# A change to a kernel

A Trainium2 kernel in raw Bass. Each change is traced through the code before it is run; then its result is given, and at the end why.

## The inputs

From the reference program:

~~~python
kernel_name = 'mk_xattn_ffn_d4_seqx_r8_f13c59'
~~~

The reference program's inputs, by name, type and shape:

~~~text
x: float32 [8, 256, 128]
ctx_1024: float32 [8, 256, 128]
mask_BxS2_ik0: int32 [8, 256]
mask_BxS2_bk0: bool [8, 256]
L0_xattn_W_Q: float32 [16, 128, 8]
L0_xattn_W_K: float32 [16, 128, 8]
L0_xattn_W_V: float32 [16, 128, 8]
L0_xattn_g_w: float32 [128, 128]
L0_xattn_g_b: float32 [128]
L0_xattn_out_w: float32 [128, 128]
L0_xattn_out_b: float32 [128]
L0_ffn_router_w: float32 [8, 128]
L0_ffn_router_b: float32 [8]
L0_ffn_w1: float32 [8, 512, 128]
L0_ffn_b1: float32 [8, 512]
L0_ffn_w2: float32 [8, 128, 512]
L0_ffn_b2: float32 [8, 128]
L1_xattn_w_cq: float32 [128]
L1_xattn_b_cq: float32 []
L1_xattn_w_c: float32 [128]
L1_xattn_b_c: float32 []
L1_xattn_w_q: float32 [128]
L1_xattn_b_q: float32 []
L1_xattn_W_l: float32 [128, 512]
L1_xattn_b_l: float32 [128]
L1_ffn_Wr: float32 [128, 8]
L1_ffn_Wu: float32 [7, 128, 512]
L1_ffn_Wg: float32 [7, 128, 512]
L1_ffn_Wd: float32 [7, 512, 128]
L1_ffn_Wu_s: float32 [128, 512]
L1_ffn_Wg_s: float32 [128, 512]
L1_ffn_Wd_s: float32 [512, 128]
L2_xattn_Wq: float32 [128, 128]
L2_xattn_bq: float32 [128]
L2_xattn_Wk: float32 [128, 128]
L2_xattn_bk: float32 [128]
L2_xattn_Wv: float32 [128, 128]
L2_xattn_bv: float32 [128]
L2_xattn_Wo: float32 [128, 128]
L2_xattn_bo: float32 [128]
L2_ffn_w1: float32 [512, 128]
L2_ffn_conv_w: float32 [512, 1, 3]
L2_ffn_conv_b: float32 [512]
L2_ffn_w2: float32 [128, 512]
L3_xattn_ln_x_w: float32 [128]
L3_xattn_ln_x_b: float32 [128]
L3_xattn_ln_l_w: float32 [128]
L3_xattn_ln_l_b: float32 [128]
L3_xattn_Wq: float32 [128, 512]
L3_xattn_Wkv: float32 [128, 1024]
L3_xattn_q_scale: float32 [64]
L3_xattn_k_scale: float32 [64]
L3_xattn_Wo: float32 [512, 128]
L3_xattn_ln_o_w: float32 [128]
L3_xattn_ln_o_b: float32 [128]
L3_ffn_router_w0: float32 [128, 32]
L3_ffn_wg0: float32 [32, 128, 64]
L3_ffn_wu0: float32 [32, 128, 64]
L3_ffn_wd0: float32 [32, 64, 128]
L3_ffn_router_w1: float32 [128, 32]
L3_ffn_wg1: float32 [32, 128, 64]
L3_ffn_wu1: float32 [32, 128, 64]
L3_ffn_wd1: float32 [32, 64, 128]
~~~

## The kernel

This version passes the check below. Parts that the changes do not touch are left out, as marked.

~~~python
from contextlib import ExitStack
import numpy as np
import concourse.bass as bass
from concourse import mybir
F32, BF16, I32, U32, U8 = mybir.dt.float32, mybir.dt.bfloat16, mybir.dt.int32, mybir.dt.uint32, mybir.dt.uint8
R32 = mybir.dt.float32r
ALU = mybir.AluOpType
ACT = mybir.ActivationFunctionType
AX = mybir.AxisListType
P = 128
B, S, D = 8, 256, 128
TILES = B * S // P
GROUPS = 4
GT = TILES // GROUPS
GN = GT * P
# ... lines 16 to 22 stand in the diff
        self.eng, self.sem, self.n, self.waited, self.told = eng, sem, 0, {}, None
    def wait_ge(self, sem, n):
        if n > self.waited.get(sem.name, 0):
            self.waited[sem.name] = n
            self.eng.wait_ge(sem, n)
    def step(self):
        self.n += 1
        self.told = (self.sem, self.n)
        return self.sem, 1
    def tell(self, sem, n):
        self.told = (sem, n)
        return sem, 1
    def settle(self):
        if self.told:
            self.wait_ge(*self.told)
class Arena:
    def __init__(self, ap, words, split_view):
        self.slab, self.split_view, self.words, self.at = ap, split_view, words, 0
    def cut(self, shape, dt=F32):
# ... lines 42 to 57 left out
        self.index, self.ap, self.clear, self.full, self.read = index, ap, clear, full, read
class Banks:
    def __init__(self, aps, full, read):
        self.aps, self.sems, self.reads = aps, full, read
        self.fulls, self.uses, self.held, self.at, self.by = [0] * 8, [0] * 8, set(), 0, {}
# ... lines 63 to 74 left out
        self.by[key] = b
        return b
    def give(self, b):
        self.held.discard(b.index)
# ... lines 79 to 82 left out
        self.index, self.ap, self.before, self.read = index, ap, before, None
class Buffers:
    def __init__(self, aps):
        self.aps, self.last, self.held, self.at, self.by = aps, [None] * len(aps), set(), 0, {}
    def take(self, *key):
        n = len(self.aps)
        while self.at % n in self.held:
            self.at += 1
        i = self.at % n
        self.at += 1
        self.held.add(i)
        self.by[key] = self.last[i] = Use(i, self.aps[i], self.last[i])
    def give(self, use, read):
        use.read = read
        self.held.discard(use.index)
    def __call__(self, *key):
        return self.by[key]
def build(nc, ins, out):
    ctx = ExitStack()
    with ctx:
        sems = {}
        def sem(name):
            if name not in sems:
                sems[name] = ctx.enter_context(nc.semaphore(name))
            return sems[name]
        def sb(name, shape, dt=F32):
            t = ctx.enter_context(nc.sbuf_tensor(name, shape, dt))
            return t[tuple(slice(None) for _ in shape)]
        T, V, A, G, Y = nc.tensor, nc.vector, nc.scalar, nc.gpsimd, nc.sync
# ... lines 112 to 115 left out
        xn = sb("xn", [P, TILES, D])
        xnT = sb("xnT", [P, TILES * P])
        ctxt = sb("ctxt", [P, TILES, D])
        ctxT = sb("ctxT", [P, TILES * P])
        ident = sb("ident", [P, P])
        identb = sb("identb", [P, P], BF16)
        ones = sb("ones", [P, P])
# ... lines 123 to 129 left out
        banks = Banks([b[:, :] for b in psum], [sem(f"bank_full{i}") for i in range(8)],
                      [sem(f"bank_read{i}") for i in range(8)])
        SIZES = {"A": 12288, "B": 12288, "C": 4384, "D": 3072, "E": 3880, "G": 4072, "W": 2328}
        slab = {}
        for k, n in SIZES.items():
            with nc.sbuf_tensor("split" + k, [P, n], R32) as t:
                split_view = t[:, :]
            slab[k] = Arena(sb("slab" + k, [P, n]), n, split_view)
# ... lines 138 to 145 stand in the diff
        x_v = ins["x"].rearrange("b (u p) d -> p (b u) d", p=P)
        c_v = ins["ctx_1024"].rearrange("b (u p) d -> p (b u) d", p=P)
        out_v = out.rearrange("b (u p) d -> p (b u) d", p=P)
        UNITS = {"L0x": 4, "L0f": 4, "L1x": 8, "L1f": 2, "L2x": 8, "L2f": 8, "L3x": 8, "L3f": 4}
        def loaded(name, n):
            return sem("in_" + name), 16 * n
        def load(name, dst, src):
            Y.dma_start(dst, src).then_inc(sem("in_" + name), 16)
        def done(name, u):
            if name == "L3x":
                return sem("l3x_added"), u + 1
            if name in ROUTED:
                return sem(name + "_added"), u + 1
            return banks(name, u, "last").read
        def x_ready(name, tiles):
# ... lines 161 to 163 left out
            before = LAYERS[k - 1]
            return done(before, (tiles * UNITS[before] - 1) // TILES)
        def tile_cols(t):
            return slice(t * P, (t + 1) * P)
        def pick_row(k):
            return identb[:, k:k + 1].to_broadcast([P, P])
        def rsqrt(n):
            v, i, y, t = rsq_v[:, 0:n], rsq_i[:, 0:n], rsq_y[:, 0:n], rsq_t[:, 0:n]
            dve.settle()
            V.tensor_scalar(i, v.bitcast(I32), 1, None, ALU.logical_shift_right).then_inc(*dve.step())
# ... lines 174 to 198 left out
        def norm_dve(name, u, n):
            ts = slice(u * n, (u + 1) * n)
            dve.wait_ge(*x_ready(name, (u + 1) * n))
            normalise(x[:, ts, :], xn[:, ts, :], n, (sem(name + "_xn"), u + 1))
        def norm_pe(name, u, n):
            b = banks.take(name, u, "xT")
            pe.wait_ge(*b.clear)
            pe.wait_ge(sem(name + "_xn"), u + 1)
            for k in range(n):
                t = T.transpose(b.ap[:, tile_cols(k)], xn[:, u * n + k, :], ident)
            t.then_inc(b.full[0])
        def norm_act(name, u, n):
            b = banks(name, u, "xT")
            act.wait_ge(*b.full)
            A.activation(xnT[:, u * n * P:(u + 1) * n * P], b.ap[:, 0:n * P], ACT.Copy).then_inc(*act.tell(*b.read))
        def add_to_x(name, u, n):
            b = banks(name, u, "last")
            ts = slice(u * n, (u + 1) * n)
            dve.wait_ge(*b.full)
            V.tensor_tensor(x[:, ts, :], b.ap[:, 0:n * P].rearrange("p (t d) -> p t d", t=n), x[:, ts, :],
                            ALU.add).then_inc(*dve.tell(*b.read))
        def nothing(u, yields):
            for _ in range(yields):
                yield
        def retention():
            H, HD = 16, 8
# ... lines 225 to 496 left out
        def router_dve(name, u, E, kind, coef, tmp):
            logits, top, ex, ssum = tmp
            b = banks(name, u, "logits")
            R = len(coef)
# ... lines 501 to 530 left out
        def router_act(name, u, R, tmp):
            for r in range(R):
                act.wait_ge(sem(name + "_below"), u * R + r + 1)
                A.activation(tmp[2], tmp[2], ACT.Exp).then_inc(*act.tell(sem(name + "_exp"), u * R + r + 1))
        def router_scratch(cut, E):
            return cut([P, GT, E]), cut([P, GT, 8]), cut([P, GT, E]), cut([P, GT])
        def split_x(name, u, xs):
            src = xnT[:, u * GN:(u + 1) * GN]
            V.tensor_copy(xs[0], src).then_inc(*dve.step())
            dve.settle()
            V.tensor_tensor(xs[1], src, xs[0].bitcast(F32), ALU.subtract).then_inc(
                *dve.tell(sem(name + "_split"), u + 1))
        def mm_split(b, w_hi, w_lo, xs):
            T.matmul(b.ap, w_hi, xs[0], start=True, stop=False, skip_group_check=True)
            T.matmul(b.ap, w_lo, xs[0], start=False, stop=False, skip_group_check=True)
            T.matmul(b.ap, w_hi, xs[1], start=False, stop=True, skip_group_check=True).then_inc(b.full[0])
        def moe_gelu():
            E, F = 8, 512
            FB = F // P
            BLK = E * FB
# ... lines 551 to 722 left out
            def wide(self, a):
                return a.unsqueeze(2).to_broadcast([P, self.T, self.E])
# ... lines 725 to 821 left out
                pool.wait_ge(sem(self.name + "_cleared"), 32)
# ... lines 823 to 844 left out
        def moe_swiglu():
            E, F, NB = 8, 512, 14
            FB = F // P
            N = "L1f"
            TU = 2 * GT
# ... lines 850 to 868 left out
                def weights(b):
                    n = u * NB + b
                    if n >= 4:
                        sync.wait_ge(*banks(N, (n - 4) // NB, "y", (n - 4) % NB).full)
                    elif n == 0:
                        sync.wait_ge(*done("L0x", 3))
                    Y.dma_start(ring[n % 4].rearrange("p a f -> p (a f)"),
                                ins["e1_w"][bass.ds(experts[b], 1), :, :].rearrange("e p f -> (e p) f")).then_inc(
                        sem(f"l1f_weights{n % 4}"), 16)
# ... lines 878 to 885 left out
                def store(b):
                    n = u * NB + b
                    sync.wait_ge(*banks(N, u, "y", b).read)
                    Y.dma_start(made_rows[u][b * P:(b + 1) * P, :], yb[n % 3]).then_inc(sem(f"l1f_stored{n % 3}"), 16)
# ... lines 890 to 914 left out
                    pe.wait_ge(sem(N + "_xn"), u + 1)
# ... lines 916 to 953 left out
                def turn(b):
                    n = u * NB + b
                    k = banks.take(N, u, "bT", b)
                    pe.wait_ge(*k.clear)
                    pe.wait_ge(sem(f"l1f_rows{b // (NB // 2)}"), 16 * (u + 1))
                    T.transpose(k.ap[:, 0:P], rowsb[:, b, :], ident).then_inc(k.full[0])
# ... lines 960 to 1000 left out
                normalise(x[:, tiles, :], xn[:, tiles, :], TU, (sem(N + "_xn"), u + 1))
# ... lines 1002 to 1051 left out
                        *(dve.tell(sem(N + "_added"), u + 1) if t == TU - 1 else dve.step()))
# ... lines 1053 to 1118 left out
                    pool.wait_ge(sem(N + "_added"), u)
# ... lines 1120 to 1295 left out
            def on_pool(u):
                yield from nothing(u, 8)
            return in_sync, on_pe, on_dve, on_act, on_pool
        def attention16():
            H, HD, C = 16, 8, 4
# ... lines 1301 to 1545 left out
                def evict(c):
                    ob = banks(N, u, "o", c)
                    act.wait_ge(*ob.full)
                    if u and c == 0:
                        act.wait_ge(*banks(N, u - 1, "oT", 1).full)
                    A.activation(OT[:, c, :], ob.ap[:, 0:S], ACT.Copy).then_inc(*act.tell(*ob.read))
# ... lines 1552 to 1591 left out
        def bitnet():
            F = 512
            FB = F // P
# ... lines 1595 to 1771 left out
            def on_act(u):
# ... lines 1773 to 1781 left out
                A.activation(z["xiT"], b.ap[:, 0:UN], ACT.Copy).then_inc(*act.tell(*b.read))
                b = banks(N, u, "dq")
                act.wait_ge(*b.full)
                A.activation(z["dq"], b.ap[:, 0:UN], ACT.Copy).then_inc(*act.tell(*b.read))
                yield
                for k in range(FB):
                    act.wait_ge(*banks(N, u, "h", k).read)
                    act.wait_ge(*win)
# ... lines 1790 to 1792 left out
                    A.activation(sT[:, k, :], sT[:, k, :], ACT.Silu).then_inc(
# ... lines 1794 to 1796 left out
                for t in range(UT):
# ... lines 1798 to 1803 left out
                    elif u:
                        act.wait_ge(*banks(N, u - 1, "last").full)
                    A.activation(hiTs[t], b.ap.bitcast(BF16)[:, 0:F], ACT.Copy).then_inc(*act.tell(*b.read))
                    yield
                yield
# ... lines 1809 to 1831 stand in the diff
            HB = H * HD // P
            N = "L3x"
            slab["B"].at = slab["W"].at = 0
            cut = slab["B"].cut
            W = cut([P, 2048])
# ... lines 1837 to 1841 left out
            win = loaded("att8", 5)
# ... lines 1843 to 1854 left out
            rs = ce([P, 4])
# ... lines 1856 to 1864 left out
            def in_sync():
# ... lines 1866 to 1878 left out
            def on_pe(u):
                z = sets[u % 2]
                K, Q, Vv = z["K"], z["Q"], z["V"]
# ... lines 1882 to 2019 left out
                V.memset(sets[0]["V"], 1.0).then_inc(*dve.tell(sem("l3x_ones"), 1))
# ... lines 2021 to 2088 left out
                    V.memset(sets[1]["V"], 1.0).then_inc(*dve.tell(sem("l3x_ones"), 2))
# ... lines 2090 to 2125 left out
            def on_act(u):
                z = sets[u % 2]
                K, Q = z["K"], z["Q"]
# ... lines 2129 to 2176 left out
                for n in range(H):
                    half = n % 2
                    for e in range(2):
# ... lines 2180 to 2188 left out
                        else:
                            A.activation(p, b.ap, ACT.Exp).then_inc(*act.tell(*b.read))
# ... lines 2191 to 2193 left out
                for i in range(2):
                    b = banks(N, u, "attT", i)
                    act.wait_ge(*b.full)
                    A.activation(atts[i], b.ap, ACT.Copy).then_inc(*act.tell(*b.read))
# ... lines 2198 to 2201 left out
            def on_pool(u):
                yield from nothing(u, 11)
                pool.wait_ge(sem("l3x_roots"), u + 1)
                for n in range(3):
                    pool.wait_ge(*banks(N, u, "kn", n).read)
                    scale(pool, n, pool.tell(sem("l3x_scaled_pool"), 3 * u + n + 1))
                yield
# ... lines 2209 to 2378 stand in the diff
            active, order = [], []
            def vacant(name, slabs):
                return not any(uses[n] & set(slabs) and finished[n] < UNITS[n] for n in LAYERS[:LAYERS.index(name)])
# ... lines 2382 to 2398 left out
            while start() or active:
                active.sort(key=lambda a: LAYERS.index(a[1]))
                for entry in list(active):
                    unit, n, second, _, u = entry
# ... lines 2403 to 2435 left out
        def sync_program():
            load("const", ident, ins["c_ident"])
            made["L0x"][0]()
            for g in range(GROUPS):
                load(f"x{g}", x[:, g * GT:(g + 1) * GT, :], x_v[:, g * GT:(g + 1) * GT, :])
                load(f"ctx{g}", ctxT[:, g * GN:(g + 1) * GN], ins["ctxT"][:, g * GN:(g + 1) * GN])
            load("ctxt", ctxt, c_v)
            load("route", before.bitcast(mybir.dt.uint16), ins["c_before"])
# ... lines 2444 to 2454 stand in the diff
                Y.dma_start(out_v[:, g * GT:(g + 1) * GT, :], x[:, g * GT:(g + 1) * GT, :]).then_inc(sem("stored"), 16)
            sync.wait_ge(sem("stored"), 16 * GROUPS)
        pe.wait_ge(*loaded("const", 1))
        pe.wait_ge(sem("constants"), 2)
        order = tensor_program()
        V.memset(ones, 1.0).then_inc(*dve.tell(sem("constants"), 1))
        dve.wait_ge(*loaded("const", 1))
        V.tensor_copy(identb, ident).then_inc(*dve.step())
        V.memset(onesb, 1.0).then_inc(*dve.tell(sem("constants"), 2))
        G.memset(zeros, 0.0).then_inc(*pool.tell(sem("zeroed"), 1))
# ... lines 2465 to 2468 left out
def constants():
    c = {}
    c["c_ident"] = np.eye(P, dtype=np.float32)
    H, HD = 16, 8
    half = HD // 2
# ... lines 2474 to 2480 left out
    mid = np.arange(S) - S // 2
# ... lines 2482 to 2496 left out
    one = np.uint16(0x3F80)
    c["c_row9"] = (np.arange(P)[None] % 32 == 9) * one
# ... lines 2499 to 2505 stand in the diff
    f = dict(constants())
    f["x"], f["ctx_1024"] = n["x"], n["ctx_1024"]
    f["ctxT"] = n["ctx_1024"].reshape(B * S, D).T
# ... lines 2509 to 2513 left out
    wide = lambda w: np.concatenate([w, np.zeros((w.shape[0], P - w.shape[1]), w.dtype)], axis=1)
# ... lines 2515 to 2527 left out
    in32 = lambda a: np.concatenate([a.reshape(-1, 16, 8), np.zeros((a.size // D, 16, 24), np.float32)],
                                    axis=2).reshape(-1, 4, P)
# ... lines 2530 to 2532 left out
    cols = np.stack([in32(n["L2_xattn_b" + c])[0] for c in "qk"])
# ... lines 2534 to 2538 left out
    f["b_conv"] = np.concatenate([n["L2_ffn_conv_w"].reshape(4, P, 3), n["L2_ffn_conv_b"].reshape(4, P, 1)],
                                 axis=2).transpose(1, 0, 2)
    f["l3_w"] = np.concatenate([n["L3_xattn_Wq"], n["L3_xattn_Wkv"],
                                n["L3_xattn_Wo"].reshape(4, P, D).transpose(1, 0, 2).reshape(P, -1)], axis=1)
    two = lambda v: np.tile(v, 2)
    f["l3_cols"] = np.stack([n["L3_xattn_ln_x_w"], n["L3_xattn_ln_x_b"], n["L3_xattn_ln_l_w"], n["L3_xattn_ln_l_b"],
                             two(n["L3_xattn_q_scale"]), two(n["L3_xattn_k_scale"])], axis=1)
# ... lines 2546 to 2554 stand in the diff
    import concourse.bacc as bacc
    from concourse.bass_utils import run_bass_kernel_spmd
# ... lines 2557 to 2564 left out
~~~

## The check

Each version is built for the chip and then run in the instruction-level simulator with its race detector on. The run must end, and the outputs must be finite and agree with the reference within bounds. A version can fail by a data race, a semaphore race, a deadlock, NaN or inf, wrong values, a read of memory that it has not written, or a refusal by the build. The simulator fills memory that was never written with NaN and refuses most reads of bytes that still belong to an earlier tile.

## Change 1, to the kernel above

~~~diff
--- before.py
+++ after.py
@@ -16,7 +16,7 @@
 EPS = 1e-5
 ROUND = 1.5 * 2.0 ** 23
 NEG = -1e9
-ROUTED = ("L1f",)
+ROUTED = ("L1f", "L3f")
 LAYERS = ("L0x", "L0f", "L1x", "L1f", "L2x", "L2f", "L3x", "L3f")
 class Lane:
     def __init__(self, eng, sem):
@@ -138,8 +138,9 @@
         keep, keep3 = slab["G"].cut, slab["W"].cut
         zeros, onesb, before = keep([P, P]), keep([P, P], BF16), keep([P, P], BF16)
         order8, blocks8 = keep([P, 8]), keep([1, 32])
+        after_route = slab["G"].at
         routed_rows, routed_made = {}, {}
-        for name, blocks, used in (("L1f", 15, 14),):
+        for name, blocks, used in (("L1f", 15, 14), ("L3f", 48, 48)):
             for u in range(2):
                 routed_rows[name, u] = nc.dram_tensor(f"{name}_rows{u}", (blocks * P, D), F32, kind="Internal").ap()
                 routed_made[name, u] = nc.dram_tensor(f"{name}_made{u}", (used * P, D), F32, kind="Internal").ap()
@@ -1809,23 +1810,6 @@
             def on_pool(u):
                 yield from nothing(u, 17)
             return in_sync, on_pe, on_dve, on_act, on_pool
-        def split3(dst, src, tmp, tells):
-            hi, mid, lo = dst
-            a, c = tmp
-            dve.settle()
-            V.tensor_copy(a, src).then_inc(*dve.step())
-            dve.settle()
-            V.tensor_copy(hi, a).then_inc(*dve.step())
-            V.tensor_tensor(c, src, a, ALU.subtract).then_inc(*dve.step())
-            dve.settle()
-            V.tensor_copy(a, c).then_inc(*dve.step())
-            dve.settle()
-            V.tensor_copy(mid, a).then_inc(*dve.step())
-            V.tensor_tensor(c, c, a, ALU.subtract).then_inc(*dve.step())
-            dve.settle()
-            V.tensor_copy(a, c).then_inc(*dve.step())
-            dve.settle()
-            V.tensor_copy(lo, a).then_inc(*dve.tell(*tells))
         def attention8():
             H, HD, M = 8, 64, 2 * S
             KT4 = M // P
@@ -2209,170 +2193,400 @@
                 yield from nothing(u, 22)
             return in_sync, on_pe, on_dve, on_act, on_pool
         def moe_small():
-            E, PAIRS = 32, 32
+            E, K, BR, CHUNK = 32, 2, 64, 4
+            SEG, TWO = 2 * GT, 2 * E
+            MORE = 16
             N = "L3f"
+            ORDER = (0, 1, 8, 2, 3, 9, 4, 5, 10, 6, 7, 11)
+            STEPS_ = len(ORDER)
             slab["A"].at = 0
             cut = slab["A"].cut
-            wg, wu, wd = cut([P, 4096]), cut([P, 4096]), cut([P, PAIRS, D])
-            wr = keep3([P, P])
-            selb = keep3([P, 16, P], BF16)
+            wg, wu, wd = cut([P, 4096]), cut([P, 4096]), cut([P, E, D])
+            wr = keep3([P, TWO])
+            rowsb = [slab["W"].cut([P, CHUNK, P]) for _ in range(3)]
             win = loaded("moe3", 5)
-            slab["G"].at = 0
+            slab["G"].at = after_route
             cut = slab["G"].cut
-            coef = [cut([P, GT, E]) for _ in range(2)]
-            tmp = router_scratch(cut, E)
-            parts = cut([P, GT, 3 * E])
-            tA, tB = cut([P, GT, E], BF16), tmp[2]
-            cTs = [[cut([3 * E, GN], BF16) for _ in range(2)] for _ in range(2)]
-            hs = [cut([P, GN]) for _ in range(3)]
-            xs = cut([P, GN], R32), slab["W"].cut([P, GN], R32)
-            ws = [slab["D"].cut([P, 2, P], R32) for _ in range(2)]
+            tables = cut([P, 160])
+            order, low, high = tables[:, 0:E], tables[:, 32:96], tables[:, 96:160]
+            d, ex, vs = cut([P, SEG, E]), cut([P, SEG, E]), cut([P, 512])
+            v = vs[:, 0:256].rearrange("p (s e) -> p s e", e=E)
+            slot = vs[:, 256:512].rearrange("p (t e) -> p t e", e=TWO)
+            below = vs[0:1, 0:512].rearrange("p (j e) -> p j e", e=E)
+            chosen = [cut([P, SEG, E], BF16) for _ in range(K)]
+            sel = cut([P, GT + 1, TWO], BF16)
+            nb, end, start, delta = cut([P, TWO]), cut([P, TWO]), cut([P, TWO]), cut([P, TWO])
+            best, less, who = cut([P, SEG]), cut([P, SEG]), [cut([P, SEG]) for _ in range(K)]
+            total, second, block = cut([P, SEG]), cut([P, SEG]), cut([1, MORE])
+            where = cut([P, K, SEG])
+            to = [cut([P, K, SEG], I32) for _ in range(2)]
+            expert = [cut([1, 2 * MORE], I32) for _ in range(2)]
+            coef = [cut([P, K, SEG]) for _ in range(2)]
+            rowsT = [cut([P, CHUNK * P]) for _ in range(2)]
+            hs = [cut([P, CHUNK * BR]) for _ in range(2)]
+            ring = [slab["D"].cut([P, 256]) for _ in range(4)] + [xnT[:, 1024 + 256 * k:1280 + 256 * k] for k in range(4)]
+            ys = [xnT[:, 512:1024], ctxT[:, 1536:2048]]
+            got = ctxT[:, 0:1536].rearrange("p (n d) -> p n d", d=D)
+            seg = lambda a: a.unsqueeze(2).to_broadcast([P, SEG, E])
+            turned = xnT[:, 0:512]
+            by_tile = lambda a: a.rearrange("p (t two) e -> p t (two e)", two=2)
+            sent, made_rows = [routed_rows[N, u] for u in range(2)], [routed_made[N, u] for u in range(2)]
             def in_sync():
                 sync.wait_ge(*done("L2x", 7))
                 load("moe3", wr, ins["r3_w"])
-                load("moe3", selb.rearrange("p a b -> p (a b)").bitcast(mybir.dt.uint16), ins["c_sel96"])
                 load("moe3", wg, ins["e3_g"])
                 load("moe3", wu, ins["e3_u"])
                 load("moe3", wd.rearrange("p a d -> p (a d)"), ins["e3_d"])
-            def on_pe(g):
-                cT = cTs[g % 2]
-                yield from nothing(g, 3)
-                norm_pe(N, g, GT)
-                yield
-                router_pe(N, g, wr, None, win)
-                yield from nothing(g, 3)
+                sync.wait_ge(*done("L2f", 7))
+                load("moe3", tables, ins["c_moe3"])
+            def rows_of(i):
+                return slice(ORDER[i] * CHUNK * P, (ORDER[i] + 1) * CHUNK * P)
+            def before_of(u, i, n):
+                return divmod(u * STEPS_ + i - n, STEPS_)
+            def on_sync(u):
+                def rows(i):
+                    m = u * STEPS_ + i
+                    if m > 2:
+                        w, k = before_of(u, i, 3)
+                        sync.wait_ge(*banks(N, w, "r", k).full)
+                    Y.dma_start(rowsb[m % 3], sent[u % 2][rows_of(i), :].rearrange("(j p) d -> p j d", p=P)).then_inc(
+                        sem(f"l3f_rows{m % 3}"), 16)
+                def store(i):
+                    m = u * STEPS_ + i
+                    sync.wait_ge(*banks(N, u, "y", i).read)
+                    if i == 0 and u > 1:
+                        sync.wait_ge(sem(N + f"_fetched{u % 2}"), 16 * K * SEG * (u // 2))
+                    Y.dma_start(made_rows[u % 2][rows_of(i), :].rearrange("(j p) d -> p j d", p=P),
+                                ys[m % 2].rearrange("p (j d) -> p j d", d=D)).then_inc(sem(f"l3f_stored{m % 2}"), 16)
+                def weights(c):
+                    n = 4 * u + c
+                    if n:
+                        w, k = divmod(n - 1, 4)
+                        sync.wait_ge(*banks(N, w, "y", ORDER.index(8 + k)).full)
+                    for j in range(8):
+                        Y.dma_start(ring[j], ins["e3_w"][bass.ds(experts[8 * c + j], 1), :, :].rearrange(
+                            "e p f -> (e p) f")).then_inc(sem(f"l3f_weights{j}"), 16)
+                yield from nothing(u, 8)
+                sync.wait_ge(sem("l3f_expert"), u + 1)
+                experts = []
+                for k in range(0, 2 * MORE, 4):
+                    _, values = nc.values_load_multi_w_load_instructions(
+                        expert[u % 2][0:1, k:k + 4], engines=[mybir.EngineType.SP], min_val=0, max_val=TWO - 1,
+                        skip_runtime_bounds_check_because="a count of experts, held below their number on the chip")
+                    experts += list(values)
+                if u == 0:
+                    sync.wait_ge(*done("L2f", 7))
+                weights(0)
+                yield from nothing(u, 9)
+                sync.wait_ge(sem(f"{N}_sent{u % 2}"), 16 * K * SEG * (u // 2 + 1))
+                for i in range(3):
+                    rows(i)
+                yield
+                for i in range(STEPS_):
+                    if i > 1:
+                        store(i - 2)
+                    if 0 < i < STEPS_ - 2:
+                        rows(i + 2)
+                    if i > 3 and i % 3 == 1:
+                        weights(i // 3)
+                    yield
+                store(STEPS_ - 2)
+                yield
+                store(STEPS_ - 1)
+                yield
+                yield from nothing(u, 7)
+            def on_pe(u):
+                yield from nothing(u, 3)
+                b = banks.take(N, u, "xT")
+                pe.wait_ge(*b.clear)
+                pe.wait_ge(sem(N + "_xn"), u + 1)
+                for k in range(GT):
+                    t = T.transpose(b.ap[:, tile_cols(k)], xn[:, u * GT + k, :], ident)
+                t.then_inc(b.full[0])
+                yield
+                b = banks.take(N, u, "logits")
+                pe.wait_ge(*b.clear)
+                pe.wait_ge(*win)
+                pe.wait_ge(*banks(N, u, "xT").read)
+                for t in range(GT):
+                    m = T.matmul(b.ap[:, t * TWO:(t + 1) * TWO], turned[:, tile_cols(t)], wr, start=True, stop=True,
+                                 skip_group_check=True)
+                m.then_inc(b.full[0])
+                yield from nothing(u, 3)
+                b = banks.take(N, u, "count")
+                o = b.ap[:, 0:(GT + 1) * TWO].rearrange("p (t e) -> p t e", e=TWO)
+                pe.wait_ge(*b.clear)
+                pe.wait_ge(sem("l3f_chosen"), u + 1)
+                T.matmul(o, before, sel, start=True, stop=False, skip_group_check=True)
+                for k in range(1, GT + 1):
+                    m = T.matmul(o[:, k:GT + 1, :], onesb, sel[:, 0:GT + 1 - k, :], start=False, stop=k == GT,
+                                 skip_group_check=True)
+                m.then_inc(b.full[0])
+                yield
+                yield from nothing(u, 9)
+                def turn(i):
+                    m = u * STEPS_ + i
+                    b = banks.take(N, u, "r", i)
+                    pe.wait_ge(*b.clear)
+                    pe.wait_ge(sem(f"l3f_rows{m % 3}"), 16 * (m // 3 + 1))
+                    for j in range(CHUNK):
+                        t = T.transpose(b.ap[:, tile_cols(j)], rowsb[m % 3][:, j, :], ident)
+                    t.then_inc(b.full[0])
+                def weights_of(i, j, side):
+                    c, rs = ORDER[i], slice(64 * side, 64 * side + 64)
+                    if c < 8:
+                        p = CHUNK * c + j
+                        cols = slice((2 * p + side) * BR, (2 * p + side + 1) * BR)
+                        return wg[:, cols], wu[:, cols], wd[rs, p, :], win
+                    k = 2 * j + side
+                    return (ring[k][:, 0:64], ring[k][:, 64:128], ring[k][rs, 128:256],
+                            (sem(f"l3f_weights{k}"), 16 * (4 * u + c - 7)))
+                def up(i):
+                    m = u * STEPS_ + i
+                    b = banks.take(N, u, "gu", i)
+                    pe.wait_ge(*b.clear)
+                    pe.wait_ge(*banks(N, u, "r", i).read)
+                    for j in range(CHUNK):
+                        for k in range(2):
+                            for side in range(2):
+                                w = weights_of(i, j, side)
+                                pe.wait_ge(*w[3])
+                                t = T.matmul(b.ap[64 * side:64 * side + 64, (CHUNK * k + j) * BR:(CHUNK * k + j + 1) * BR],
+                                             w[k], rowsT[m % 2][:, (2 * j + side) * BR:(2 * j + side + 1) * BR],
+                                             start=j == 0 and k == 0, stop=True, skip_group_check=True)
+                    t.then_inc(b.full[0])
+                def down(i):
+                    m = u * STEPS_ + i
+                    b = banks.take(N, u, "y", i)
+                    pe.wait_ge(*b.clear)
+                    pe.wait_ge(*banks(N, u, "gu", i).read)
+                    for j in range(CHUNK):
+                        for side in range(2):
+                            rs = slice(64 * side, 64 * side + 64)
+                            t = T.matmul(b.ap[rs, tile_cols(j)], hs[m % 2][rs, j * BR:(j + 1) * BR],
+                                         weights_of(i, j, side)[2], start=j == 0, stop=True, skip_group_check=True)
+                    t.then_inc(b.full[0])
+                turn(0)
+                yield "next"
+                for i in range(STEPS_):
+                    if i + 1 < STEPS_:
+                        turn(i + 1)
+                    up(i)
+                    if i:
+                        down(i - 1)
+                    yield
+                down(STEPS_ - 1)
+                yield
+                yield from nothing(u, 8)
+            def choose(u):
+                b = banks(N, u, "logits")
+                lg = b.ap[:, 0:SEG * E].rearrange("p (s e) -> p s e", e=E)
+                rank = order.unsqueeze(1).to_broadcast([P, SEG, E])
+                dve.wait_ge(*b.full)
+                dve.settle()
+                V.reduce_max(best, lg, AX.X).then_inc(*dve.step())
+                dve.settle()
+                if u:
+                    dve.wait_ge(sem("l3f_exp"), 2 * u)
+                V.tensor_tensor(d, lg, seg(best), ALU.subtract).then_inc(*dve.tell(*b.read))
+                dve.settle()
+                V.scalar_tensor_tensor(v, d, 0.0, rank, ALU.is_ge, ALU.mult).then_inc(*dve.step())
+                dve.settle()
+                V.reduce_max(who[0], v, AX.X).then_inc(*dve.step())
+                dve.settle()
+                V.tensor_tensor(chosen[0], rank, seg(who[0]), ALU.is_equal).then_inc(*dve.step())
+                dve.settle()
+                dve.wait_ge(sem("l3f_exp"), 2 * u + 1)
+                V.scalar_tensor_tensor(d, chosen[0], -1e30, d, ALU.mult, ALU.add).then_inc(*dve.step())
+                dve.settle()
+                V.reduce_max(less, d, AX.X).then_inc(*dve.tell(sem("l3f_less"), u + 1))
+                dve.settle()
+                V.tensor_tensor(v, d, seg(less), ALU.subtract).then_inc(*dve.step())
+                dve.settle()
+                V.scalar_tensor_tensor(v, v, 0.0, rank, ALU.is_ge, ALU.mult).then_inc(*dve.step())
+                dve.settle()
+                V.reduce_max(who[1], v, AX.X).then_inc(*dve.step())
+                dve.settle()
+                V.tensor_tensor(chosen[1], rank, seg(who[1]), ALU.is_equal).then_inc(*dve.step())
+                dve.settle()
+                V.tensor_tensor(sel[:, 0:GT, :], by_tile(chosen[0]), by_tile(chosen[1]), ALU.add).then_inc(
+                    *dve.tell(sem("l3f_chosen"), u + 1))
+                dve.wait_ge(sem("l3f_exp"), 2 * u + 2)
+                V.reduce_sum(total, ex, AX.X).then_inc(*dve.step())
+                dve.settle()
+                V.reciprocal(total, total).then_inc(*dve.step())
+                dve.settle()
+                V.tensor_scalar(coef[u % 2][:, 0, :], total, 0.5, None, ALU.mult).then_inc(*dve.step())
+                dve.settle()
+                V.tensor_tensor(coef[u % 2][:, 1, :], coef[u % 2][:, 0, :], second, ALU.mult).then_inc(*dve.step())
+            def plan(u):
+                b = banks(N, u, "count")
+                o = b.ap[:, 0:(GT + 1) * TWO].rearrange("p (t e) -> p t e", e=TWO)
+                wide = lambda a: a.unsqueeze(1).to_broadcast([P, GT, TWO])
+                dve.wait_ge(*b.full)
+                V.tensor_scalar(nb, o[:, GT, :], 1.0 / BR, 31.5 / BR - 1.0, ALU.mult, ALU.add).then_inc(*dve.step())
+                dve.settle()
+                V.tensor_scalar(nb, nb, ROUND, ROUND, ALU.add, ALU.subtract).then_inc(*dve.step())
+                dve.settle()
+                V.tensor_scalar(nb, nb, 0.0, None, ALU.max).then_inc(*dve.step())
+                dve.settle()
                 for r in range(2):
-                    yield
-                    yield
-                    b = banks.take(N, g, "cT", r)
-                    pe.wait_ge(*b.clear)
-                    pe.wait_ge(sem("l3f_parts"), 2 * g + r + 1)
-                    for t in range(GT):
-                        m = T.transpose(b.ap[0:3 * E, tile_cols(t)], parts[:, t, :], ident)
-                    m.then_inc(b.full[0])
-                    yield
-                yield "next"
-                acc = None
-                def down(p):
-                    pe.wait_ge(*banks(N, g, "c", p).read)
-                    for t in range(GT):
-                        m = T.matmul(acc.ap[:, tile_cols(t)], hs[(g * PAIRS + p) % 3][:, tile_cols(t)], wd[:, p, :],
-                               start=p == 0 and t == 0, stop=p == PAIRS - 1, skip_group_check=True)
-                    m.then_inc(*((acc.full[0], 1) if p == PAIRS - 1 else (sem("l3f_down"), 1)))
-                pe.wait_ge(sem("L3f_split"), g + 1)
-                for p in range(PAIRS):
-                    if p == 0:
-                        acc = banks.take(N, g, "last", hold=True)
-                        pe.wait_ge(*acc.clear)
-                    bs = [banks.take(N, g, "g", p), banks.take(N, g, "u", p)]
-                    bc = banks.take(N, g, "c", p)
-                    for j, b in enumerate(bs):
-                        n = 2 * (g * PAIRS + p) + j
-                        pe.wait_ge(*b.clear)
-                        pe.wait_ge(sem("l3f_w"), n + 1)
-                        mm_split(b, ws[n % 2][:, 0, :], ws[n % 2][:, 1, :], xs)
-                    pe.wait_ge(*bc.clear)
-                    pe.wait_ge(*banks(N, g, "cT", p // 16).read)
-                    T.matmul(bc.ap, selb[0:3 * E, p % 16, :], cT[p // 16],
-                             start=True, stop=True, skip_group_check=True).then_inc(bc.full[0])
-                    if p > 1:
-                        down(p - 2)
-                    yield
-                down(PAIRS - 2)
-                down(PAIRS - 1)
-                banks.give(acc)
-                yield
-            def on_dve(g):
-                norm_dve(N, g, GT)
-                yield from nothing(g, 4)
-                if g == 0:
+                    g = slice(r * E, (r + 1) * E)
+                    V.tensor_tensor_scan(end[:, g], ones[:, 0:E], nb[:, g], 0.0, ALU.mult, ALU.add).then_inc(*dve.step())
+                dve.settle()
+                V.tensor_tensor(start, end, nb, ALU.subtract).then_inc(*dve.step())
+                dve.settle()
+                V.scalar_tensor_tensor(delta, start, float(BR), high, ALU.mult, ALU.add).then_inc(*dve.step())
+                dve.settle()
+                V.scalar_tensor_tensor(slot, o[:, 0:GT, :], BR - 0.5, wide(delta), ALU.is_ge, ALU.mult).then_inc(
+                    *dve.step())
+                dve.settle()
+                V.tensor_tensor(slot, slot, o[:, 0:GT, :], ALU.add).then_inc(*dve.tell(*b.read))
+                dve.settle()
+                V.tensor_tensor(slot, slot, wide(low), ALU.add).then_inc(*dve.step())
+                for k in range(K):
+                    dve.settle()
+                    V.tensor_tensor(by_tile(v), slot, by_tile(chosen[k]), ALU.mult).then_inc(*dve.step())
+                    dve.settle()
+                    V.reduce_sum(where[:, k, :], v, AX.X).then_inc(*dve.step())
+                dve.settle()
+                if u > 1:
+                    dve.wait_ge(*done(N, u - 2))
+                V.tensor_copy(to[u % 2], where).then_inc(*dve.tell(sem("l3f_to"), u + 1))
+                dve.settle()
+                for r in range(2):
+                    V.tensor_tensor(below, end[0:1, r * E:(r + 1) * E].unsqueeze(1).to_broadcast([1, MORE, E]),
+                                    blocks8[0:1, 0:MORE].unsqueeze(2).to_broadcast([1, MORE, E]),
+                                    ALU.is_le).then_inc(*dve.step())
+                    dve.settle()
+                    V.reduce_sum(block, below, AX.X).then_inc(*dve.step())
+                    dve.settle()
+                    V.tensor_scalar(expert[u % 2][0:1, r * MORE:(r + 1) * MORE], block, float(E - 1), float(r * E),
+                                    ALU.min, ALU.add).then_inc(
+                        *(dve.tell(sem("l3f_expert"), u + 1) if r else dve.step()))
+            def on_dve(u):
+                if u == 0:
                     dve.wait_ge(*done("L2f", 7))
-                if g:
-                    dve.wait_ge(*banks(N, g - 1, "cT", 1).full)
-                router_dve(N, g, E, "half", coef, tmp)
-                yield from nothing(g, 3)
-                for r in range(2):
-                    if r:
-                        dve.wait_ge(*banks(N, g, "cT", 0).full)
-                    split3([parts[:, :, j * E:(j + 1) * E] for j in range(3)], coef[r], (tA, tB),
-                           (sem("l3f_parts"), 2 * g + r + 1))
-                    yield
-                    yield
-                    yield
-                yield
-                dve.wait_ge(*banks(N, g, "xT").read)
-                if g:
-                    dve.wait_ge(*banks(N, g - 1, "u", PAIRS - 1).full)
-                split_x(N, g, xs)
-                for p in range(PAIRS):
-                    h = hs[(g * PAIRS + p) % 3]
-                    b = banks(N, g, "u", p)
+                    V.memset(sel, 0.0).then_inc(*dve.step())
+                norm_dve(N, u, GT)
+                yield from nothing(u, 4)
+                dve.wait_ge(*win)
+                choose(u)
+                yield from nothing(u, 3)
+                plan(u)
+                yield from nothing(u, 10)
+                yield
+                def evict(i):
+                    m = u * STEPS_ + i
+                    b = banks(N, u, "y", i)
                     dve.wait_ge(*b.full)
-                    dve.wait_ge(*banks(N, g, "g", p).read)
-                    V.tensor_tensor(h, b.ap, h, ALU.mult).then_inc(*dve.tell(*b.read))
-                    b = banks(N, g, "c", p)
-                    dve.wait_ge(*b.full)
-                    dve.settle()
-                    V.tensor_tensor(h, b.ap, h, ALU.mult).then_inc(*dve.tell(*b.read))
-                    yield
-                add_to_x(N, g, GT)
-                yield
-            def on_act(g):
-                yield from nothing(g, 3)
-                norm_act(N, g, GT)
-                yield
-                router_act(N, g, 2, tmp)
-                yield from nothing(g, 3)
-                for r in range(2):
-                    yield
-                    yield
-                    b = banks(N, g, "cT", r)
+                    if m > 1:
+                        dve.wait_ge(sem(f"l3f_stored{m % 2}"), 16 * (m // 2))
+                    V.tensor_copy(ys[m % 2], b.ap).then_inc(*dve.tell(*b.read))
+                for i in range(STEPS_):
+                    m = u * STEPS_ + i
+                    b = banks(N, u, "gu", i)
+                    dve.wait_ge(sem("l3f_silu"), m + 1)
+                    V.tensor_tensor(hs[m % 2], b.ap[:, 256:512], hs[m % 2], ALU.mult).then_inc(*dve.tell(*b.read))
+                    if i:
+                        evict(i - 1)
+                    yield
+                evict(STEPS_ - 1)
+                yield
+                yield from nothing(u, 6)
+                for t in range(GT):
+                    dve.wait_ge(sem(f"{N}_fetched{u % 2}"), 16 * K * (SEG * (u // 2) + 2 * t + 2))
+                    for k in range(4):
+                        n, g = u * GT + t, 2 * t + k // 2
+                        dve.settle()
+                        V.scalar_tensor_tensor(x[:, n, :], got[:, t % 3 * 4 + k, :], coef[u % 2][:, k % 2, g:g + 1],
+                                               x[:, n, :], ALU.mult, ALU.add).then_inc(
+                            *(dve.step() if k < 3 else dve.tell(sem("l3f_tile"), (GT - 1) * u + t + 1) if t < GT - 1 else
+                              dve.tell(sem(N + "_added"), u + 1)))
+                yield
+                yield
+            def on_act(u):
+                yield from nothing(u, 3)
+                b = banks(N, u, "xT")
+                act.wait_ge(*b.full)
+                if u == 0:
+                    act.wait_ge(*done("L2x", 7))
+                else:
+                    act.wait_ge(*banks(N, u - 1, "logits").full)
+                A.activation(turned, b.ap, ACT.Copy).then_inc(*act.tell(*b.read))
+                yield
+                act.wait_ge(*banks(N, u, "logits").read)
+                A.activation(ex, d, ACT.Exp).then_inc(*act.tell(sem("l3f_exp"), 2 * u + 1))
+                act.wait_ge(sem("l3f_less"), u + 1)
+                A.activation(second, less, ACT.Exp).then_inc(*act.tell(sem("l3f_exp"), 2 * u + 2))
+                yield from nothing(u, 4)
+                yield from nothing(u, 9)
+                def turned_rows(i):
+                    m = u * STEPS_ + i
+                    b = banks(N, u, "r", i)
                     act.wait_ge(*b.full)
-                    if g > 1:
-                        act.wait_ge(*banks(N, g - 2, "c", PAIRS - 1).full)
-                    A.activation(cTs[g % 2][r], b.ap[0:3 * E, :], ACT.Copy).then_inc(*act.tell(*b.read))
-                    yield
-                yield
-                for p in range(PAIRS):
-                    n = g * PAIRS + p
-                    b = banks(N, g, "g", p)
+                    if m > 1:
+                        w, k = before_of(u, i, 2)
+                        act.wait_ge(*banks(N, w, "gu", k).full)
+                    A.activation(rowsT[m % 2], b.ap, ACT.Copy).then_inc(*act.tell(*b.read))
+                turned_rows(0)
+                yield
+                for i in range(STEPS_):
+                    m = u * STEPS_ + i
+                    if i + 1 < STEPS_:
+                        turned_rows(i + 1)
+                    b = banks(N, u, "gu", i)
                     act.wait_ge(*b.full)
-                    if p >= 3:
-                        act.wait_ge(sem("l3f_down"), n - 2 - g)
-                    elif g:
-                        act.wait_ge(*banks(N, g - 1, "last").full)
-                    A.activation(hs[n % 3], b.ap, ACT.Silu).then_inc(*act.tell(*b.read))
-                    yield
-                yield
-            def on_pool(g):
-                def split_w(p, j):
-                    n = 2 * (g * PAIRS + p) + j
-                    w = ws[n % 2]
-                    src = (wg, wu)[j][:, tile_cols(p)]
-                    if n > 1:
-                        pool.wait_ge(*banks(N, (n // 2 - 1) // PAIRS, "gu"[j], (n // 2 - 1) % PAIRS).full)
-                    G.tensor_copy(w[:, 0, :], src).then_inc(*pool.step())
-                    pool.settle()
-                    G.tensor_tensor(w[:, 1, :], src, w[:, 0, :].bitcast(F32), ALU.subtract).then_inc(
-                        *pool.tell(sem("l3f_w"), n + 1))
-                yield from nothing(g, 14)
-                pool.wait_ge(*win)
-                if g == 0:
-                    pool.wait_ge(*done("L2f", 7))
-                split_w(0, 0)
-                split_w(0, 1)
-                for p in range(PAIRS):
-                    if p + 1 < PAIRS:
-                        split_w(p + 1, 0)
-                        split_w(p + 1, 1)
-                    yield
-                yield
-            return in_sync, on_pe, on_dve, on_act, on_pool
+                    if m > 1:
+                        w, k = before_of(u, i, 2)
+                        act.wait_ge(*banks(N, w, "y", k).full)
+                    A.activation(hs[m % 2], b.ap[:, 0:256], ACT.Silu).then_inc(*act.tell(sem("l3f_silu"), m + 1))
+                    yield
+                yield
+                yield from nothing(u, 8)
+            def on_pool(u):
+                yield from nothing(u, 8)
+                pool.wait_ge(sem("l3f_to"), u + 1)
+                if u == 0:
+                    pool.wait_ge(sem(N + "_cleared"), 32)
+                elif u > 1:
+                    for k in range(3):
+                        m = (u - 1) * STEPS_ - 1 - k
+                        pool.wait_ge(sem(f"l3f_rows{m % 3}"), 16 * (m // 3 + 1))
+                for t in range(GT):
+                    for k in range(4):
+                        G.indirect_dma_start(
+                            sent[u % 2], bass.IndirectOffsetOnAxis(
+                                ap=to[u % 2][:, k % 2, 2 * t + k // 2:2 * t + k // 2 + 1].bitcast(U32), axis=0),
+                            xn[:, u * GT + t, :], None).then_inc(sem(f"{N}_sent{u % 2}"), 16)
+                yield
+                yield from nothing(u, 9)
+                yield from nothing(u, STEPS_)
+                yield
+                yield
+                yield
+                yield
+                for k in range(2):
+                    m = (u + 1) * STEPS_ - 1 - k
+                    pool.wait_ge(sem(f"l3f_stored{m % 2}"), 16 * (m // 2 + 1))
+                if u:
+                    pool.wait_ge(*done(N, u - 1))
+                for t in range(GT):
+                    if t == 3:
+                        pool.wait_ge(sem("l3f_tile"), (GT - 1) * u + 1)
+                    for k in range(4):
+                        G.indirect_dma_start(
+                            got[:, t % 3 * 4 + k, :], None, made_rows[u % 2], bass.IndirectOffsetOnAxis(
+                                ap=to[u % 2][:, k % 2, 2 * t + k // 2:2 * t + k // 2 + 1].bitcast(U32),
+                                axis=0)).then_inc(sem(f"{N}_fetched{u % 2}"), 16)
+                yield
+                yield from nothing(u, 4)
+            return in_sync, on_pe, on_dve, on_act, on_pool, on_sync
         made = {"L0x": retention(), "L0f": moe_gelu(), "L1x": bidaf(), "L1f": moe_swiglu(), "L2x": attention16(),
                 "L2f": bitnet(), "L3x": attention8(), "L3f": moe_small()}
         SLABS = {"L0x": ("B", "CE", ""), "L0f": ("A", "DW", ""), "L1x": ("", "E", ""), "L1f": ("B", "CD", ""),
                  "L2x": ("AE", "AE", ""), "L2f": ("", "CD", ""), "L3x": ("BW", "E", "CD"), "L3f": ("A", "G", "")}
-        STEPS = {"L0x": 1, "L0f": 2, "L1x": 1, "L1f": 1, "L2x": 1, "L2f": 1, "L3x": 1, "L3f": .75}
+        STEPS = {"L0x": 1, "L0f": 2, "L1x": 1, "L1f": 1, "L2x": 1, "L2f": 1, "L3x": 1, "L3f": 1}
         def tensor_program():
             uses = {n: set("".join(SLABS[n])) | set("" if n[1] == "3" else "G") for n in LAYERS}
             started, finished, asked = dict.fromkeys(LAYERS, 0), dict.fromkeys(LAYERS, 0), []
@@ -2444,11 +2658,12 @@
             load("route", order8, ins["c_order"])
             load("route", blocks8, ins["c_blocks"])
             sync.wait_ge(sem("zeroed"), 1)
-            for u in range(2):
-                rows = routed_rows["L1f", u]
-                n = rows.shape[0] // P
-                Y.dma_start(rows.rearrange("(n p) d -> p n d", p=P),
-                            zeros.unsqueeze(1).to_broadcast([P, n, P])).then_inc(sem("L1f_cleared"), 16)
+            for name in ROUTED:
+                for u in range(2):
+                    rows = routed_rows[name, u]
+                    n = rows.shape[0] // P
+                    Y.dma_start(rows.rearrange("(n p) d -> p n d", p=P),
+                                zeros.unsqueeze(1).to_broadcast([P, n, P])).then_inc(sem(name + "_cleared"), 16)
             stepwise(5, order)
             for g in range(GROUPS):
                 sync.wait_ge(*done("L3f", g))
@@ -2499,7 +2714,9 @@
     c["c_before"] = (p[:, None] < p[None, :]) * one
     c["c_order"] = np.broadcast_to(8.0 - np.arange(8, dtype=np.float32)[None], (P, 8))
     c["c_blocks"] = np.arange(32, dtype=np.float32)[None]
-    c["c_sel96"] = ((p[:, None] % 32 == np.arange(2048)[None, :] // 64) & (p[:, None] < 96)) * one
+    e = np.arange(64)
+    c["c_moe3"] = np.broadcast_to(np.concatenate([
+        32.0 - np.arange(32), 64.0 * e, 4096 - 64 + 1024 * (e // 32) - 64.0 * e])[None], (P, 160)).astype(np.float32)
     return c
 def layout(i):
     n = {k: np.asarray(v) for k, v in i.items()}
@@ -2546,9 +2763,11 @@
     f["l3_lno"] = np.broadcast_to(np.stack([n["L3_xattn_ln_o_w"], n["L3_xattn_ln_o_b"]])[None], (P, 2, D))
     keep = n["mask_BxS2_bk0"]
     f["bmask_row"], f["bmask_cols"] = np.broadcast_to(keep.reshape(1, -1), (P, B * S)), keep.reshape(TILES, P).T
-    f["r3_w"] = wide(np.concatenate([n["L3_ffn_router_w0"], n["L3_ffn_router_w1"]], axis=1))
+    f["r3_w"] = np.concatenate([n["L3_ffn_router_w0"], n["L3_ffn_router_w1"]], axis=1)
     for a, b in (("g", "wg"), ("u", "wu")):
         f["e3_" + a] = np.concatenate([n[f"L3_ffn_{b}{r}"] for r in range(2)]).transpose(1, 0, 2).reshape(D, -1)
+    g3, u3, d3 = (np.concatenate([n[f"L3_ffn_{w}{r}"] for r in range(2)]) for w in ("wg", "wu", "wd"))
+    f["e3_w"] = np.concatenate([g3, u3, np.concatenate([d3, d3], axis=1)], axis=2)
     f["e3_d"] = np.concatenate([n[f"L3_ffn_wd{r}"] for r in range(2)]).reshape(32, P, D).transpose(1, 0, 2).reshape(P, -1)
     return {k: np.ascontiguousarray(v) for k, v in f.items()}
 def kernel(**inputs):
~~~

### Trace

1. Hunks in diff order.
 - `ROUTED` gains L3f, so `done("L3f", u)` becomes `L3f_added`, value u+1.
 - `after_route` marks slab G after the routing constants, and DRAM `L3f_rows`/`L3f_made` of 48*128 rows appear.
 - `split3` goes.
 - `moe_small` is rewritten as a routed layer: slabs A, G, W and D, columns of `xnT` and `ctxT`, banks xT/logits/count/r/gu/y, new `l3f_*` semaphores and a sync program.
 - `STEPS["L3f"]` becomes 1.
 - The clearing loop covers both routed layers.
 - `c_moe3`, an unpadded `r3_w` and `e3_w` replace or join inputs.

2. Space. G after routing constants: 128+64+64+8+32 = 296 words. Add tables 160, d/ex/vs 1024, chosen 256, sel 160, nb/end/start/delta 256, best/less/who 32, total/second/block 32, where 16, to 32, expert 64, coef 32, rowsT 1024, hs 512. The sum is 3896 of 4072. Does W grow? wr 64 + rowsb 1536 = 1600 words, against 128+1024+512 = 1664 before, so it shrinks. D asks for 1024 words instead of 512; its starting point is left out. Slab A is unchanged at 12288.

3. Constants. G no longer restarts at 0, so `zeros`, `onesb`, `before` and `blocks8` keep their bytes. `win` is five loads: wr, wg, wu, wd, tables. `tables` is 32+64+64 = 160 wide, as is `c_moe3`. The tables load waits `done("L2f", 7)`, and DVE waits the same before `V.memset(sel, 0.0)`, so G has no older user.

4. Counting. `o` has 5*64 = 320 columns, inside one bank. The first matmul has start=True over all of it; k=1..4 adds `sel[0:5-k]` to `o[k:]`, so o[:,4] = sel0+sel1+sel2+sel3. `before` is p<q, an exclusive rank. sel[4] is the zeroed tile. The flags follow the Trainium skill's PSUM page: one clear, then accumulation where the bit is set.

5. Slots. nb for count 64 is 0.492 rounded to 0, for 65 it is 0.508 rounded to 1, for 0 it is -0.508 rounded to -1, then max 0. For rank 64 the slot is 64+64e+64*start+4032+1024r-64e = 4096+1024r+64*start. Extra rows per router are bounded by 512*2 = 1024, and nb totals at most 16 blocks. The highest row is below 6144 = 48*128. `below` counts ends not above j, clipped to 31, plus 32r: the right expert.

6. Weights. A main chunk c<8 uses pair 4c+j and columns (2p+side)*64 of wg, with wd rows 64*side of pair p, matching the layout. Spill chunk 8 uses ring k=2j+side, expert 8*(c-8)+k. `e3_w` row is 64 gate, 64 up, 128 down columns with down doubled over partitions, so `ring[k][rs,128:256]` is right on both halves. The semaphore 16*(4u+c-7) for c=8, u=0 is 16.

7. PSUM starts in `up`/`down`. Each side's first matmul (j=0, k=0) clears the bank for its own two quadrants; later ones write other columns whose bits are clear, thus overwrite. Side 0 covers partitions 0-63, side 1 64-127. `down` uses two row tiles writing one bank, but in different quadrants; the measured collision is per bank and quadrant, although the guide's wording is wider. It stays a small doubt.

8. Router order. ACT exp of d waits logits.read; DVE alters d only after `l3f_exp` 2u+1; ACT exp of `less` waits `l3f_less`; DVE overwrites `less` only after `l3f_exp` 2u+2. The next unit's first write of d waits 2u. `second` is rewritten after `l3f_less` u+1, with many settles after its last reader. All close.

9. Rings. rows m=0,1,2 go first, then i=1..9 loads 3..11. m=12 waits r of (0,9). rowsT waits gu of m-2, hs waits y of m-2, ys waits 16*(m//2) on its own slot's store. weights(1), (2), (3) come at i=4,7,10, waiting y at indices 2,5,8; chunks 9,10,11 run at steps 5,8,11. Unit 1's weights(0) waits y at index 11. Each slot semaphore has one DMA in flight.

10. DRAM. `sent` waits 256 per unit parity, all 16 scatters. Unit 2's scatter waits rows m=11,10,9, unit 0's last three. Clearing waits 32, both DMAs. Unit 2's stores wait fetched 256. The gather waits stores m=11 and 10; earlier ones precede them slot by slot. Padding rows are zero or old finite data.

11. The gather semaphore. DVE waits 64(t+1) while up to 12 gathers increment the same `fetched`. Can t=1's increments fill t=0's 64? The Trainium skill's DMA page says two DMAs in flight sharing a semaphore can meet a wait early, since engines finish independently. On silicon this is a real hole. Whether the simulator's detector counts increments from one Pool queue as unordered is not printed. It is the strongest suspicion, with stage C its name, and it does not close in the code.

12. Steps and deadlock. PE: turn(0) at 17, up at 18..29, last down at 30. DVE loop from 18, adds at 37. Pool scatter at 8, gather at 34. Sync rows at 17, stores end at 31. All end at 39. Pool at t=3 waits `l3f_tile` from DVE step 37. Could another L3f unit close a ring? It would need its scatter (8+o) after 34 and its DVE use (18+o) before 37: o>26 and o<19, impossible. An L3x unit whose pool scaling falls between is possible, but its DVE lines and the scheduler are left out.

13. Shared columns. `turned` waits L2x 7, the xnT ring waits L2f 7. `ys` and `got` follow through dependencies. L3x's use of xnT or ctxT is left out; its ctx input appears to go through `ctxt`. SP takes 32 loaded values per unit; its register limit is not printed.

14. Weighing. Arithmetic, layouts, ring reuse and DRAM order hold. The riskiest new access is DVE's read of `got` after an intermediate `fetched` count; its closing line, `dve.wait_ge(sem(f"{N}_fetched{u % 2}"), ...)`, counts exactly 64 per tile and holds only if the single Pool queue's increments are taken in order. The forecast leans to a pass, with a semaphore race next, then a hang between Pool and DVE.

Verdict before the run: it passes the check (chance of passing: 62 in 100).

### Result

The version failed with a semaphore race.

~~~text
SemaphoreRace: DVE (I-13871) waits for semaphore $224 L3f_fetched0 >= 64, which can be met by Pool (I-18722) (incremented it to 16), Pool (I-18725) (incremented it to 32), Pool (I-18728) (incremented it to 48), Pool (I-18731) (incremented it to 64) and also by Pool (I-18746) (incremented it to 144), Pool (I-18749) (incremented it to 160), Pool (I-18752) (incremented it to 176), Pool (I-18755) (incremented it to 192): on hardware the wait may pass after either.
~~~

## Trying a fix

Step 11 found it: DVE (I-13871) waits `L3f_fetched0` >= 64 for tile 0, counted by Pool's first four gathers (16 to 64); its ninth to twelfth (144 to 192), tile 2's, are equally in flight. Each `got` slot needs its own semaphore.

~~~diff
--- before.py
+++ after.py
@@ -2256,5 +2256,5 @@
                     sync.wait_ge(*banks(N, u, "y", i).read)
                     if i == 0 and u > 1:
-                        sync.wait_ge(sem(N + f"_fetched{u % 2}"), 16 * K * SEG * (u // 2))
+                        sync.wait_ge(*done(N, u - 2))
                     Y.dma_start(made_rows[u % 2][rows_of(i), :].rearrange("(j p) d -> p j d", p=P),
                                 ys[m % 2].rearrange("p (j d) -> p j d", d=D)).then_inc(sem(f"l3f_stored{m % 2}"), 16)
@@ -2496,5 +2496,6 @@
                 yield from nothing(u, 6)
                 for t in range(GT):
-                    dve.wait_ge(sem(f"{N}_fetched{u % 2}"), 16 * K * (SEG * (u // 2) + 2 * t + 2))
+                    per_unit = 2 if t % 3 == 0 else 1
+                    dve.wait_ge(sem(f"{N}_fetched{t % 3}"), 64 * (per_unit * u + t // 3 + 1))
                     for k in range(4):
                         n, g = u * GT + t, 2 * t + k // 2
@@ -2579,5 +2580,5 @@
                             got[:, t % 3 * 4 + k, :], None, made_rows[u % 2], bass.IndirectOffsetOnAxis(
                                 ap=to[u % 2][:, k % 2, 2 * t + k // 2:2 * t + k // 2 + 1].bitcast(U32),
-                                axis=0)).then_inc(sem(f"{N}_fetched{u % 2}"), 16)
+                                axis=0)).then_inc(sem(f"{N}_fetched{t % 3}"), 16)
                 yield
                 yield from nothing(u, 4)
~~~

Each slot now has four gathers in flight, all counted. Tile 3 reuses slot 0 only after `l3f_tile`, and the next unit's gathers follow `done(N, u - 1)`. Slot 0 gains 128 a unit, slots 1 and 2 gain 64. The store waits for `done(N, u - 2)`, which `plan` already required, so no cycle is added. One more semaphore is used. Left-out users of `xnT` or `ctxT` may still hide another race. Chance of passing: 82 in 100.

The patched version passed the check.

The run confirms that the message is gone and that nothing hidden behind it fails the check; the patched version was not run on a chip. The patch cures the fault: each wait takes every increment that can be outstanding on its slot's semaphore. It gives up no overlap: three tiles' gathers stay in flight, and `plan` already waited for `done(N, u - 2)`. No run tested that moved wait in `store` alone.

## Why change 1 failed

The deciding rule is in the Trainium skill's DMA page: with two DMAs in flight on one semaphore, early engine completions of the later one can fill the count before the earlier has landed. Before the change nothing was at risk here, since the dense `moe_small` had no gathers. A chip could be harmed too: DVE could read stale bytes of `got` (not run).

The trace in hindsight. Step 11 asked the right question and cited the deciding rule, then left it open because the detector's treatment of "increments from one Pool queue" was not printed. Step 14 turned that into a pass, saying the count "holds only if the single Pool queue's increments are taken in order". The page cited in step 11 denies that premise: the 16 engines finish independently, and nothing orders DMAs across them.

Printed code sufficed: only `if t == 3` waits for `l3f_tile`, so unit 0's first DVE wait took a third of what could be outstanding. By contrast, `sent` is awaited at the whole of a unit's sixteen scatters, and the scatters of the next unit of that parity come after that wait, which is why that shared semaphore is sound.

Step 14's possible hang between Pool and DVE has no support in the results. The patched version keeps the `l3f_tile` wait and the step structure and ran to the end. Step 7's doubt about row tiles sharing a bank is in code that the repair leaves alone; the pass settles nothing about the chip there. The sums in step 2 hold on recount.

To carry over. When several DMAs in flight increment one semaphore, compare each wait value with the total that can be outstanding: a wait for part of it does not name which DMAs have landed, even when one queue issues them all. A wait for the full total of the group is sound when every increment that it does not count is ordered after the wait, or after the increments that it counts.
